# A change to a kernel

A Trainium2 kernel in raw Bass. Each change is traced through the code before it is run; then its result is given, and at the end why.

## The inputs

The reference program's inputs, by name, type and shape:

~~~text
x: float32 [4, 512, 512]
ctx_1024: float32 [4, 512, 256]
g_xattn: float32 [1]
g_ffn: float32 [1]
L0_xattn_in_proj_w: float32 [512, 256]
L0_xattn_conv_w: float32 [512, 4]
L0_xattn_conv_b: float32 [512]
L0_xattn_x_proj_w: float32 [48, 512]
L0_xattn_dt_proj_w: float32 [512, 16]
L0_xattn_dt_proj_b: float32 [512]
L0_xattn_A_log: float32 [512, 16]
L0_xattn_D: float32 [512]
L0_ffn_w_ln1: float32 [512]
L0_ffn_wq: float32 [512, 512]
L0_ffn_bq: float32 [512]
L0_ffn_wk: float32 [512, 512]
L0_ffn_bk: float32 [512]
L0_ffn_wv: float32 [512, 512]
L0_ffn_bv: float32 [512]
L0_ffn_wo: float32 [512, 512]
L0_ffn_w_ln2: float32 [512]
L0_ffn_w_router: float32 [512, 8]
L0_ffn_w_gate_e: float32 [8, 512, 352]
L0_ffn_w_up_e: float32 [8, 512, 352]
L0_ffn_w_down_e: float32 [8, 352, 512]
L0_ffn_w_sh_gate: float32 [512, 1408]
L0_ffn_w_sh_up: float32 [512, 1408]
L0_ffn_w_sh_down: float32 [1408, 512]
L0_ffn_w_sh_eg: float32 [512, 1]
~~~

## The kernel

This version passes the check below. Parts that the changes do not touch are left out, as marked.

~~~python
import numpy as np
from contextlib import ExitStack
import concourse.bass as bass
from concourse import mybir
B, L, H = 4, 512, 512
DC = 256
DI, NS, DR = 512, 16, 16
TAPS = 4
NH, HD = 16, 32
NE, EI = 8, 352
NU = 12
P = 128
T4 = L // P
KC = H // P
HB = 2
TH = HB * T4
CW = [128, 128, 96]
NCH = len(CW)
NG = HB
GW = KC * 2 * EI
DW = NCH * H
ROUTE = 10
MASKED = -3.0e38
def build(nc, x_in, ctx_in, gates_in, w_in_in, chan_in, xproj_in, dtproj_in, watt_in, bqk_in,
# ... lines 25 to 29 left out
    ds = bass.ds
    SCALE = float(HD) ** -0.5
    ctx = ExitStack()
    with ctx:
        def sem(name):
            return ctx.enter_context(nc.semaphore(name))
# ... lines 36 to 40 left out
        xs = keep("xs", [P, B * T4, H])
        ident = keep("ident", [P, P])
# ... lines 43 to 45 left out
        chan = keep("chan", [P, T4, TAPS + 3 + NS])
        aneg = keep("aneg", [P, T4, NS])
        gates = keep("gates", [P, 2])
        tg = keep("tg", [P, 4])
        tgq = keep("tgq", [P, 1])
        mhalf, eps5, eps6, mone, perh = [keep(n, [P, T4]) for n in ("mhalf", "eps5", "eps6", "mone", "perh")]
        tick = keep("tick", [P, 1])
        wln = keep("wln", [P, 2, KC])
        cmb = keep("cmb", [P, B * T4, NU])
# ... lines 55 to 57 left out
        wah = mid("wah", [P, KC, 4 * H], f32r)
        wal = mid("wal", [P, KC, 4 * H], f32r)
# ... lines 60 to 95 left out
        h1h = att("h1h", [P, KC, L], f32r)
        h1l = att("h1l", [P, KC, L], f32r)
        QK = att("QK", [P, 2 * T4, L])
        V = att("V", [P, T4, H])
# ... lines 100 to 105 stand in the diff
        ri = att("ri", [P, T4, NH])
        cn = att("cn", [P, H])
        cth = att("cth", [P, KC, P], f32r)
        ctl = att("ctl", [P, KC, P], f32r)
# ... lines 110 to 126 left out
        exa = arena(s3)
        wgr = exa("wgr", [P, GW])
        wdr = exa("wdr", [P, DW])
        wgh = exa("wgh", [P, KC, 2 * EI], f32r)
        wgl = exa("wgl", [P, KC, 2 * EI], f32r)
        wdh = exa("wdh", [P, NCH, H], f32r)
        wdl = exa("wdl", [P, NCH, H], f32r)
        fah = exa("fah", [P, NCH, HB * L], f32r)
        fal = exa("fal", [P, NCH, HB * L], f32r)
# ... lines 136 to 141 stand in the diff
        A45 = pb("A45", [P, 2, L])
        A67 = pb("A67", [P, 2, L])
        bank = [t[:, k, :] for t in (A01, A23, A45, A67) for k in range(2)]
        Q = bank[0:4]
        DA = bank[4:6]
        HT = bank[6:8]
        SB = [A01, A23]
# ... lines 149 to 154 stand in the diff
        consts = sem("consts")
        scanw_in = [sem(f"scan_weights_loaded{h}") for h in range(2)]
        ddiag_s = sem("ddiag_made")
        rows_made = sem("rows_of_constants_made")
        z_bn, z_mv, z_norm, z_n, z_t, z_done = [sem("z_" + n) for n in
                                                ("stats", "meanvar", "norm", "normed", "tanh", "done")]
        xp_mm, cv_init, cv_tap, u_t, u_done = [sem(n) for n in
                                               ("inproj_ready", "conv_started", "conv_tap", "u_tanh", "u_done")]
        xd_mm, xd_ready, b_stored = sem("xdbl_product"), sem("xdbl_ready"), sem("b_stored")
        bb_in = [sem("b_rows_loaded0"), sem("b_rows_loaded1")]
        ct_mm, ct_ready = sem("c_transposed"), sem("c_ready")
        dt_mm, dt_abs, dt_rel, dt_e, dt_l, dl_done, du_done = [sem("delta_" + n) for n in
                                                               ("product", "abs", "relu", "exp", "log", "done", "times_u")]
        yi_mm, yi_done, zT_ready = sem("du_term_product"), sem("y_started"), sem("z_transposed")
        dA_ready, gb_ready, scan_done = sem("decay_ready"), sem("input_ready"), sem("scan_done")
        hT_ready, y_acc, y_z, x1_done = sem("states_transposed"), sem("y_added"), sem("y_gated"), sem("x1_done")
        wraw_in, wah_done, wal_done = sem("att_weights_loaded"), sem("att_weights_hi"), sem("att_weights_lo")
# ... lines 172 to 187 left out
        gt, gt_e, gt_t, att_done = sem("gating_step"), sem("gating_exp"), sem("gating_tanh"), sem("attention_done")
        wg_in, wd_in = sem("gate_up_loaded"), sem("down_loaded")
        wgh_s, wgl_s, wdh_s, wdl_s = sem("gate_up_hi"), sem("gate_up_lo"), sem("down_hi"), sem("down_lo")
# ... lines 191 to 196 stand in the diff
        C_SC = 8
        C_HT = 8
        C_YA = 4
        C_GB = 4
        C_WL = 1
        C_DA = 8
        C2 = 2
        C1 = 1
# ... lines 205 to 216 stand in the diff
            e.wait_ge(h2l_kept, T4 * HB * (half + 1))
        def experts_ended(e, half):
            e.wait_ge(d_acc, NU * TH * (half + 1) + C_DA)
        @block.sync
        def _(sp):
# ... lines 222 to 227 left out
            def scan_stage(half):
                if half:
                    experts_ended(sp, half - 1)
                sp.dma_start(cT[:], ctx_in[half]).then_inc(ctx_in_s[half], 16)
                for dst, src in ((w_in[:], w_in_in), (xproj[:], xproj_in), (dtproj[:], dtproj_in)):
                    sp.dma_start(dst, src).then_inc(scanw_in[half], 16)
                if half == 0:
                    load_consts()
                    for h in range(2):
                        sp.dma_start(xs[:, h * TH:(h + 1) * TH, :], x_in[h]).then_inc(x_in_s[h], 16)
                with sp.Fori(HB * half, HB * half + HB) as g:
                    for c in range(KC // HB):
                        sp.wait_ge(wal_done, (KC // HB) * g + c + C_WL)
                        sp.dma_start(wraw[:], watt_in[:, (g - HB * half) * (KC // HB) + c, :]
                                     ).then_inc(wraw_in, 16)
                    sp.wait_ge(xd_ready, g + 1)
                    sp.dma_start(b_scratch[g], xd[DR:DR + NS, :]).then_inc(b_stored, 16)
                    with sp.Fori(0, NS // NL) as i:
                        sp.wait_ge(b_stored, 16 * g + 16 + C_BST)
                        for s in range(2):
                            sp.wait_ge(gb_ready, NS * g + NL * i + 2 * s - 2 + C_GB)
                            sp.dma_start(BB[:, s], b_scratch[g, ds(NL * i + 2 * s, 2), :]
                                         .partition_broadcast(P)).then_inc(bb_in[s], 16)
            def attention_stage(half):
                scan_ended(sp, half)
# ... lines 253 to 270 stand in the diff
        @block.tensor
        def _(pe):
            pe.sem_inc(hT_ready, C_HT)
# ... lines 274 to 284 left out
            def scan_stage(half):
# ... lines 286 to 290 left out
                with pe.Fori(HB * half, HB * half + HB) as g:
# ... lines 292 to 328 left out
                    with pe.Fori(0, NS // NL) as i:
                        for n in range(NL):
                            step = NS * g + NL * i + n
                            pe.wait_ge(scan_done, T4 * step + T4 + C_SC)
                            for tt in range(T4):
                                pe.wait_ge(y_acc, T4 * step + tt - 1 + C_YA)
                                for et in range(T4):
                                    mm = nc.tensor.transpose(HT[tt % 2][:, et * P:(et + 1) * P],
                                                             HS[:, n % 2, et, tt * P:(tt + 1) * P], ident[:])
                                mm.then_inc(hT_ready, 1)
            def attention_stage(half):
                scan_ended(pe, half)
# ... lines 341 to 346 stand in the diff
                    pe.wait_ge(a_hp, T4 * g + T4)
                    for k in range(KC):
                        for tt in range(T4):
                            mm = nc.tensor.transpose(bank[k][:, tt * P:(tt + 1) * P],
# ... lines 351 to 374 left out
                    def scores(u):
                        i, hpair = divmod(u, NH // 2)
                        W = P * (i + 1)
# ... lines 378 to 449 left out
                            finish(u // 8 - 1, (1, 2, 4, 6).index(u % 8))
                    weigh(31)
                    for step in range(4):
# ... lines 453 to 471 stand in the diff
                            pe.wait_ge(f_al, NG * NCH * k + NCH * (tt // T4 + 1) + C2)
                        pe.wait_ge(d_acc, TH * k + tt - 1 + C_DA)
                        split_product(FD[tt % 2],
# ... lines 475 to 482 stand in the diff
        def _(act):
            for s in (qb_ready, ex_done, f_ah):
                act.sem_inc(s, C2)
# ... lines 486 to 497 left out
            def scan_stage(half):
# ... lines 499 to 501 left out
                with act.Fori(HB * half, HB * half + HB) as g:
# ... lines 503 to 544 left out
                    with act.Fori(0, NS // NL) as i:
                        for n in range(NL):
                            step = NS * g + NL * i + n
                            for et in range(T4):
                                act.wait_ge(scan_done, T4 * step + et - 1 + C_SC)
                                nc.scalar.activation(DA[et % 2], DL[:, et, :], ACT.Exp,
                                                     scale=aneg[:, et, ds(NL * i + n, 1)]).then_inc(dA_ready, 1)
            def attention_stage(half):
# ... lines 553 to 558 stand in the diff
                    act.wait_ge(att_done, g + C1)
                    for tt in range(T4):
                        nc.scalar.activation(XL[:, tt, :], xs[:, ds(T4 * g + tt, 1), :], ACT.Identity,
                                             bias=ast[:, 2, tt:tt + 1], scale=ast[:, 1, tt:tt + 1]
# ... lines 563 to 577 left out
                    def probs(u):
                        i, hpair = divmod(u, NH // 2)
                        W = P * (i + 1)
# ... lines 581 to 588 left out
                    def copy_even(u):
                        W = P * (u // (NH // 2) + 1)
# ... lines 591 to 618 left out
                    for step in range(3):
                        finish(3, step)
                    act.wait_ge(gt, GT * g + 2)
                    nc.scalar.activation(pr[:, 1], pr[:, 0], ACT.Exp).then_inc(gt_e, 1)
# ... lines 623 to 656 stand in the diff
        def _(dve):
            dve.sem_inc(x1_done, C_X1)
            dve.sem_inc(scan_done, C_SC)
            dve.sem_inc(y_acc, C_YA)
# ... lines 661 to 666 stand in the diff
                for t in range(T4):
                    nc.vector.bn_stats(six[:, t, :], rows[:, ds(T4 * g + t, 1), :]).then_inc(s_six, 1)
                dve.wait_ge(s_six, (T4 + 1) * g + T4)
                nc.vector.memset(tick[:], 0.0).then_inc(s_six, 1)
                for t in range(T4):
                    nc.vector.bn_aggr(two[:, t, :], six[:, t, :]).then_inc(s_two, 1)
            def scan_stage(half):
# ... lines 674 to 681 left out
                with dve.Fori(HB * half, HB * half + HB) as g:
# ... lines 683 to 729 left out
                    for tt in range(T4):
                        dve.wait_ge(y_z, T4 * g + tt + 1)
                        nc.vector.scalar_tensor_tensor(xs[:, ds(T4 * g + tt, 1), :], YA[:, tt, :], tg[:, 2:3],
                                                       xs[:, ds(T4 * g + tt, 1), :], ALU.mult, ALU.add
                                                       ).then_inc(x1_done, 1)
            def attention_stage(half):
                scan_ended(dve, half)
# ... lines 737 to 742 stand in the diff
                    for k in range(KC):
                        dve.wait_ge(h1_hi, KC * g + k + 1)
                        nc.vector.scalar_tensor_tensor(h1l[:, k, :], bank[k], wln[:, 0, k:k + 1],
# ... lines 746 to 759 left out
                    def row_max(u):
                        W = P * (u // (NH // 2) + 1)
# ... lines 762 to 767 left out
                    def copy_odd(u):
                        W = P * (u // (NH // 2) + 1)
# ... lines 770 to 842 left out
                    step_(nc.vector.tensor_scalar(cmb[:, ds(T4 * g, T4), 0:NE], cc[:, 0], tg[:, 3:4], None, ALU.mult))
                    nc.vector.tensor_copy(cmb[:, ds(T4 * g, T4), NE:NU],
                                          gs[:, 0, :].unsqueeze(2).broadcast_to([P, T4, NU - NE])
# ... lines 846 to 854 stand in the diff
                        nc.vector.scalar_tensor_tensor(fp[rows, s % 2, :], ft[rows, s % 2, :], 1.0,
                                                       FG[s % 2][rows, :], ALU.add, ALU.mult).then_inc(f_p, 1)
                        dve.wait_ge(f_p, S0 + s + 1 + C2)
                        dve.wait_ge(f_ah, S0 + s - 1 + C2)
# ... lines 859 to 878 stand in the diff
            pool.sem_inc(wgl_s, C1)
            pool.sem_inc(wdl_s, C1)
            for row, value in ((mhalf, -0.5), (eps5, 1e-5), (eps6, 1e-6), (mone, -1.0), (perh, 1.0 / H)):
                nc.gpsimd.memset(row[:], value).then_inc(rows_made, 1)
            pool.wait_ge(rows_made, 5)
            def scan_stage(half):
                if half:
                    experts_ended(pool, half - 1)
                with pool.Fori(HB * half, HB * half + HB) as g:
                    pool.wait_ge(z_mv, T4 * g + T4)
                    nc.gpsimd.tensor_tensor(zst[:, 0, :], mv[:, :, 1], eps5[:], ALU.add).then_inc(z_norm, 1)
                    pool.wait_ge(z_norm, 4 * g + 1)
                    nc.gpsimd.tensor_tensor(zst[:, 1, :], zst[:, 0, :], mhalf[:], ALU.pow).then_inc(z_norm, 1)
                    pool.wait_ge(z_norm, 4 * g + 2)
                    nc.gpsimd.tensor_tensor(zst[:, 2, :], mv[:, :, 0], zst[:, 1, :], ALU.mult).then_inc(z_norm, 1)
                    pool.wait_ge(z_norm, 4 * g + 3)
                    nc.gpsimd.tensor_tensor(zst[:, 3, :], zst[:, 2, :], mone[:], ALU.mult).then_inc(z_norm, 1)
                    for c in range(KC // HB):
                        q = (KC // HB) * g + c
                        pool.wait_ge(wah_done, q + 1)
                        k = (g - HB * half) * (KC // HB) + c
                        nc.gpsimd.tensor_tensor(wal[:, ds(k, 1), :], wraw[:].unsqueeze(1),
                                                wah[:, ds(k, 1), :].bitcast(f32),
                                                ALU.subtract).then_inc(wal_done, 1)
                    with pool.Fori(0, NS // NL) as i:
                        pool.wait_ge(du_done, g + 1)
                        pool.wait_ge(yi_done, T4 * g + T4)
                        for n in range(NL):
                            step = NS * g + NL * i + n
                            if n % 2 == 0:
                                pool.wait_ge(bb_in[n // 2], 16 * ((NS // NL) * g + i + 1))
                            pool.wait_ge(scan_done, T4 * step - T4 + C_SC)
                            nc.gpsimd.tensor_tensor(GB[:, n % 2], DU[:],
                                                    BB[:, n // 2, n % 2, :].unsqueeze(1).broadcast_to([P, T4, L]),
                                                    ALU.mult).then_inc(gb_ready, 1)
            def attention_stage(half):
                scan_ended(pool, half)
                pool.wait_ge(attc_in[half], 80)
                with pool.Fori(HB * half, HB * half + HB) as g:
# ... lines 918 to 935 left out
                    for i in range(T4):
# ... lines 937 to 947 left out
                        nc.gpsimd.tensor_tensor(h2l[:, :, ds((g - HB * half) * L + i * P, P)], hw[:],
                                                cth[:].bitcast(f32), ALU.subtract).then_inc(h2l_kept, 1)
                        nc.gpsimd.tensor_tensor(ctl[:], hw[:], cth[:].bitcast(f32), ALU.subtract
# ... lines 951 to 973 stand in the diff
    a = {k: np.asarray(v) for k, v in inputs.items()}
    f = np.float32
    def rows(w, k):
# ... lines 977 to 979 left out
    chan = np.concatenate([a["L0_xattn_conv_w"], a["L0_xattn_conv_b"][:, None], a["L0_xattn_dt_proj_b"][:, None],
                           a["L0_xattn_D"][:, None], a["L0_xattn_A_log"]], axis=1)
# ... lines 982 to 1021 left out
    b_scratch = nc.dram_tensor("b_scratch", (B, NS, L), mybir.dt.float32).ap()
# ... lines 1023 to 1026 left out
~~~

## The check

Each version is built for the chip and then run in the instruction-level simulator with its race detector on. The run must end, and the outputs must be finite and agree with the reference within bounds. A version can fail by a data race, a semaphore race, a deadlock, NaN or inf, wrong values, a read of memory that it has not written, or a refusal by the build. The simulator fills memory that was never written with NaN and refuses most reads of bytes that still belong to an earlier tile.

## Change 1, to the kernel above

~~~diff
--- before.py
+++ after.py
@@ -100,6 +100,7 @@
         EX = att("EX", [P, 2, 2, L])
         PT = att("PT", [P, 2, 2, L])
         QB, RC, RS = EX[:, 0], EX[:, 1], PT[:, 0]
+        wagain = [t[:].rearrange("p a b l -> p (a b l)") for t in (EX, PT)]
         nm = att("nm", [P, 2, 2])
         nb = att("nb", [P, 2, 2])
         rs = att("rs", [P, T4, NH])
@@ -136,6 +137,23 @@
         ft = exa("ft", [P, 2, L])
         fp = exa("fp", [P, 2, L])
         fa = exa("fa", [P, 2, L])
+        ew_in = exa("ew_in", [P, DC // P, DI])
+        exproj = exa("exproj", [P, T4, DR + 2 * NS])
+        edtproj = exa("edtproj", [DR, DI])
+        eddiag = exa("eddiag", [P, T4, P])
+        ecT = exa("ecT", [P, HB, DC // P, L])
+        eDL = exa("eDL", [P, T4, L])
+        eDU = exa("eDU", [P, T4, L])
+        eZS = exa("eZS", [P, T4, L])
+        eYA = exa("eYA", [P, T4, L])
+        eHS = exa("eHS", [P, 2, L])
+        eGB = exa("eGB", [P, 2, L])
+        exd = exa("exd", [DR + 2 * NS, L])
+        eCt = exa("eCt", [P, T4, NS])
+        eBB = exa("eBB", [P, 2, L])
+        ebn = exa("ebn", [P, T4, 6])
+        emv = exa("emv", [P, T4, 2])
+        ezst = exa("ezst", [P, 4, T4])
         s3.close()
         A01 = pb("A01", [P, 2, L])
         A23 = pb("A23", [P, 2, L])
@@ -149,6 +167,11 @@
         PB = A45
         CX, WK = bank[6], bank[7]
         FG, FU, FD = bank[0:2], bank[2:4], bank[4:6]
+        EB = bank[6:8]
+        UQ = NU // HB
+        UP = 2
+        UN = UQ - UP
+        SU = 16
         const_in = sem("const_in")
         x_in_s = [sem(f"x_loaded{h}") for h in range(2)]
         ctx_in_s = [sem(f"ctx_loaded{h}") for h in range(2)]
@@ -191,6 +214,12 @@
         gu_mm, f_t, f_p, f_a, f_ah, f_al = [sem(n) for n in
                                             ("gate_up_product", "gate_tanh", "gate_done", "act_ready", "act_hi", "act_lo")]
         d_mm, d_acc, stored = sem("down_product"), sem("down_added"), sem("out_stored")
+        z_t4, z_d4, u_t4, u_d4 = [sem(n) for n in ("z_tanh_part", "z_done_part", "u_tanh_part", "u_done_part")]
+        gb4, y4 = sem("input_part_ready"), sem("y_part_added")
+        watt_in_s = [sem("att_weights_loaded_even"), sem("att_weights_loaded_odd")]
+        wah2, wal2 = sem("att_weights_hi_again"), sem("att_weights_lo_again")
+        C_G4 = 8
+        C4 = 4
         C_X1 = 4
         C_BST = 16
         C_ZT = 1
@@ -205,12 +234,34 @@
         NL = 4
         GT = 27
         block = ctx.enter_context(nc.Block())
+        def beside(unit, before, step, after):
+            def run(e, prepare=None):
+                for g in range(HB, B):
+                    k0 = UQ * (g - HB)
+                    for n in range(UP):
+                        unit(k0 + n, lambda j, *late, n=n: before(g, SU * n + j, *late))
+                    prepare and prepare(g)
+                    last = g == B - 1
+                    with e.Fori(0, UN - last) as i:
+                        unit(i + (k0 + UP), lambda j, *late: step(g, i, j, *late))
+                    if last:
+                        unit(k0 + UQ - 1, lambda j, *late: step(g, UN - 1, j, *late), more=False)
+                    after(g)
+            return run
+        def nth(g, i, j):
+            return T4 * NS * g + SU * i + j
+        def column(i, j):
+            n = i * (SU // T4) + j // T4
+            return slice(n, n + 1) if isinstance(n, int) else ds(n, 1)
         def wait_apart(e, what, value):
             e.wait_ge(const_in, 96)
             e.wait_ge(what, value)
         def scan_ended(e, half):
             e.wait_ge(x1_done, T4 * HB * (half + 1) + C_X1)
-            e.wait_ge(wal_done, KC * (half + 1) + C_WL)
+            if half:
+                experts_ended(e, half - 1)
+            else:
+                e.wait_ge(wal_done, KC + C_WL)
         def attention_ended(e, half):
             e.wait_ge(att_done, HB * (half + 1) + C1)
             e.wait_ge(h2h_kept, T4 * HB * (half + 1))
@@ -253,18 +304,45 @@
                 for dst, src in ((bqk[:], bqk_in), (bvb[:], bv_in.partition_broadcast(P)),
                                  (rope[:], rope_in), (perm[:], perm_in), (rtw[:], route_in)):
                     sp.dma_start(dst, src).then_inc(attc_in[half], 16)
+                if half:
+                    for c in range(KC):
+                        if c >= 2:
+                            sp.wait_ge(wal2, c - 1)
+                        sp.dma_start(wagain[c % 2], watt_in[:, c, :]).then_inc(watt_in_s[c % 2], 16)
             def expert_stage(half):
                 attention_ended(sp, half)
-                with sp.Fori(NU * half, NU * half + NU) as k:
-                    u = k - NU * half
-                    sp.wait_ge(wgl_s, k + C1)
-                    sp.dma_start(wgr[:], wffn_in[u, :, 0:GW]).then_inc(wg_in, 16)
-                    sp.wait_ge(wdl_s, k + C1)
-                    sp.dma_start(wdr[:], wffn_in[u, :, GW:GW + DW]).then_inc(wd_in, 16)
+                K0 = NU * half
+                def unit(k):
+                    sp.wait_ge(wgl_s, KC * k + C1)
+                    sp.dma_start(wgr[:], wffn_in[k - K0, :, 0:GW]).then_inc(wg_in, 16)
+                    sp.wait_ge(wdl_s, NCH * k + C1)
+                    sp.dma_start(wdr[:], wffn_in[k - K0, :, GW:GW + DW]).then_inc(wd_in, 16)
+                if half:
+                    with sp.Fori(K0, K0 + NU) as k:
+                        unit(k)
+                else:
+                    sp.dma_start(wgr[:], wffn_in[0, :, 0:GW]).then_inc(wg_in, 16)
+                    sp.dma_start(wdr[:], wffn_in[0, :, GW:GW + DW]).then_inc(wd_in, 16)
+                    sp.dma_start(ecT[:], ctx_in[1]).then_inc(ctx_in_s[1], 16)
+                    for dst, src in ((ew_in[:], w_in_in), (exproj[:], xproj_in), (edtproj[:], dtproj_in)):
+                        sp.dma_start(dst, src).then_inc(scanw_in[1], 16)
+                    for g in range(HB, B):
+                        for k in range(UQ * (g - HB), UQ * (g - HB) + UP):
+                            if k:
+                                unit(k)
+                        sp.wait_ge(xd_ready, g + 1)
+                        sp.dma_start(b_scratch[g], exd[DR:DR + NS, :]).then_inc(b_stored, 16)
+                        sp.wait_ge(b_stored, 16 * g + 16 + C_BST)
+                        with sp.Fori(0, UN) as i:
+                            unit(i + (UQ * (g - HB) + UP))
+                            for n in range(SU // T4):
+                                sp.wait_ge(gb4, T4 * NS * (g - HB) + SU * i + T4 * (n - 2) + T4 + C_G4)
+                                sp.dma_start(eBB[:, n % 2, :], b_scratch[g, ds(4 * i + n, 1), :]
+                                             .partition_broadcast(P)).then_inc(bb_in[n % 2], 16)
                 experts_ended(sp, half)
                 sp.dma_start(out[half], xs[:, half * TH:(half + 1) * TH, :]).then_inc(stored, 16)
+            scan_stage(0)
             for half in range(2):
-                scan_stage(half)
                 attention_stage(half)
                 expert_stage(half)
             sp.wait_ge(stored, 32)
@@ -341,6 +419,8 @@
                 pe.wait_ge(attc_in[half], 80)
                 pe.wait_ge(consts, 7)
                 pe.wait_ge(rt_split, 2 * (half + 1))
+                if half:
+                    pe.wait_ge(wal2, KC)
                 with pe.Fori(HB * half, HB * half + HB) as g:
                     U0 = 32 * g
                     pe.wait_ge(att_done, g + C1)
@@ -453,19 +533,21 @@
                         finish(3, step)
             def expert_stage(half):
                 attention_ended(pe, half)
-                with pe.Fori(NU * half, NU * half + NU) as k:
-                    pe.wait_ge(wgh_s, k + 1)
-                    pe.wait_ge(wgl_s, k + 1 + C1)
+                def unit(k, place=lambda j: None, more=True):
+                    pe.wait_ge(wgh_s, KC * k + KC)
+                    pe.wait_ge(wgl_s, KC * k + KC + C1)
                     for s in range(NG * NCH):
                         grp, c = divmod(s, NCH)
                         pe.wait_ge(f_a, NG * NCH * k + s - 1 + C2)
-                        for o, bk in ((0, FG), (EI, FU)):
+                        for j, o, bk in ((0, 0, FG), (1, EI, FU)):
                             mm = split_product(bk[s % 2][0:CW[c], :],
                                                [lambda j, w=w: w[:, j, o + c * P:o + c * P + CW[c]] for w in (wgh, wgl)],
                                                [lambda j, w=w: w[:, j, grp * L:(grp + 1) * L] for w in (h2h, h2l)], KC)
-                        mm.then_inc(gu_mm, 1)
-                    pe.wait_ge(wdh_s, k + 1)
-                    pe.wait_ge(wdl_s, k + 1 + C1)
+                            if j:
+                                mm.then_inc(gu_mm, 1)
+                            place(2 * s + j)
+                    pe.wait_ge(wdh_s, NCH * k + NCH)
+                    pe.wait_ge(wdl_s, NCH * k + NCH + C1)
                     for tt in range(TH):
                         if tt % T4 == 0:
                             pe.wait_ge(f_ah, NG * NCH * k + NCH * (tt // T4 + 1) + C2)
@@ -475,8 +557,82 @@
                                       [lambda c, w=w: w[0:CW[c], c, tt * P:(tt + 1) * P] for w in (fah, fal)],
                                       [lambda c, w=w: w[0:CW[c], c, :] for w in (wdh, wdl)], NCH
                                       ).then_inc(d_mm, 1)
+                        if tt % 2 == 0:
+                            place(2 * NG * NCH + tt // 2)
+                def before(g, j):
+                    if j in (0, 2, 4, 6):
+                        et = j // 2
+                        if et == 0:
+                            pe.wait_ge(x1_done, T4 * g + C_X1)
+                        if et >= 2:
+                            pe.wait_ge(cv_tap, 12 * g + 3 * (et - 2) + 3)
+                        for k in range(DC // P):
+                            mm = nc.tensor.matmul(EB[et % 2], ew_in[:, k, et * P:(et + 1) * P],
+                                                  ecT[:, g - HB, k, :], start=(k == 0), stop=(k == DC // P - 1))
+                        mm.then_inc(xp_mm, 1)
+                    if j == 12:
+                        pe.wait_ge(u_d4, T4 * (g - HB) + T4)
+                        for et in range(T4):
+                            mm = nc.tensor.matmul(EB[0][0:DR + 2 * NS, :], exproj[:, et, :], eDU[:, et, :],
+                                                  start=(et == 0), stop=(et == T4 - 1))
+                        mm.then_inc(xd_mm, 1)
+                    if j == 13:
+                        wait_apart(pe, xd_ready, g + 1)
+                        n3 = DR + 2 * NS
+                        for tt in range(T4):
+                            mm = nc.tensor.transpose(EB[1][:, tt * n3:(tt + 1) * n3],
+                                                     exd[:, tt * P:(tt + 1) * P], ident[0:n3, 0:n3])
+                        mm.then_inc(ct_mm, 1)
+                    if j in (15, 17, 19, 21):
+                        et = (j - 15) // 2
+                        if et == 1:
+                            pe.wait_ge(ct_ready, g + 1)
+                        if et >= 2:
+                            pe.wait_ge(dt_abs, T4 * g + et - 1)
+                            pe.wait_ge(dt_rel, T4 * g + et - 1)
+                        nc.tensor.matmul(EB[et % 2], edtproj[:, et * P:(et + 1) * P], exd[0:DR, :],
+                                         start=True, stop=True).then_inc(dt_mm, 1)
+                    if j in (26, 27, 28, 29):
+                        tt = j - 26
+                        if tt == 0:
+                            pe.wait_ge(dt_abs, T4 * g + T4)
+                            pe.wait_ge(dt_rel, T4 * g + T4)
+                        if tt >= 2:
+                            pe.wait_ge(yi_done, T4 * g + tt - 1)
+                        for et in range(T4):
+                            mm = nc.tensor.matmul(EB[tt % 2][:, et * P:(et + 1) * P],
+                                                  eDU[:, et, tt * P:(tt + 1) * P], eddiag[:, et, :],
+                                                  start=True, stop=True)
+                        mm.then_inc(yi_mm, 1)
+                def step(g, i, j):
+                    q = nth(g, i, j)
+                    pe.wait_ge(scan_done, q + 1 + C_SC)
+                    pe.wait_ge(y4, q - T4 * NS * HB + C4)
+                    for tt in range(T4):
+                        mm = nc.tensor.transpose(EB[1][:, tt * P:(tt + 1) * P],
+                                                 eHS[:, j % 2, tt * P:(tt + 1) * P], ident[:])
+                    mm.then_inc(hT_ready, 1)
+                def after(g):
+                    for tt in range(T4):
+                        if tt == 0:
+                            pe.wait_ge(scan_done, T4 * NS * (g + 1) + C_SC)
+                            pe.wait_ge(y4, T4 * NS * (g + 1 - HB) + C4)
+                        if tt >= 2:
+                            pe.wait_ge(y_z, T4 * g + tt - 1)
+                        for rt in range(T4):
+                            mm = nc.tensor.transpose(EB[tt % 2][:, rt * P:(rt + 1) * P],
+                                                     eZS[:, rt, tt * P:(tt + 1) * P], ident[:])
+                        mm.then_inc(zT_ready, 1)
+                if half:
+                    with pe.Fori(NU, 2 * NU) as k:
+                        unit(k)
+                else:
+                    pe.wait_ge(ctx_in_s[1], 16)
+                    pe.wait_ge(scanw_in[1], 48)
+                    pe.wait_ge(ddiag_s, 2 * T4)
+                    beside(unit, before, step, after)(pe)
+            scan_stage(0)
             for half in range(2):
-                scan_stage(half)
                 attention_stage(half)
                 expert_stage(half)
         @block.scalar
@@ -553,6 +709,10 @@
                 scan_ended(act, half)
                 act.wait_ge(attc_in[half], 80)
                 nc.scalar.activation(rth[:], rtw[:], ACT.Copy).then_inc(rt_split, 1)
+                if half:
+                    for c in range(KC):
+                        act.wait_ge(watt_in_s[c % 2], 16 * (c // 2 + 1))
+                        nc.scalar.activation(wah[:, c, :], wagain[c % 2], ACT.Copy).then_inc(wah2, 1)
                 with act.Fori(HB * half, HB * half + HB) as g:
                     U0 = 32 * g
                     act.wait_ge(a_norm, 8 * g + 8)
@@ -623,34 +783,107 @@
                     nc.scalar.activation(gs[:, 3, :], lg[:, :, NE], ACT.Tanh, scale=0.5).then_inc(gt_t, 1)
             def expert_stage(half):
                 attention_ended(act, half)
-                with act.Fori(NU * half, NU * half + NU) as k:
+                def split(k, c):
+                    if c == 0:
+                        act.wait_ge(wg_in, 16 * k + 16)
+                        act.wait_ge(gu_mm, NG * NCH * k + C1)
+                    nc.scalar.activation(wgh[:, c, :], wgr[:, c * 2 * EI:(c + 1) * 2 * EI], ACT.Copy
+                                         ).then_inc(wgh_s, 1)
+                def unit(k, place=lambda j: None, more=True):
                     S0 = NG * NCH * k
-                    act.wait_ge(wg_in, 16 * k + 16)
-                    act.wait_ge(gu_mm, S0 + C1)
-                    nc.scalar.activation(wgh[:], wgr[:].rearrange("p (k n) -> p k n", k=KC), ACT.Copy
-                                         ).then_inc(wgh_s, 1)
+                    def tanh(s):
+                        act.wait_ge(gu_mm, S0 + s + 1 + C1)
+                        act.wait_ge(f_p, S0 + s - 1 + C2)
+                        nc.scalar.activation(ft[0:CW[s % NCH], s % 2, :], FG[s % 2][0:CW[s % NCH], :], ACT.Tanh,
+                                             scale=0.5).then_inc(f_t, 1)
                     def round_act(s):
                         grp, c = divmod(s, NCH)
                         act.wait_ge(f_a, S0 + s + 1 + C2)
                         nc.scalar.activation(fah[0:CW[c], c, grp * L:(grp + 1) * L], fa[0:CW[c], s % 2, :],
                                              ACT.Copy).then_inc(f_ah, 1)
-                    for s in range(NG * NCH):
-                        c = s % NCH
-                        act.wait_ge(gu_mm, S0 + s + 1 + C1)
-                        act.wait_ge(f_p, S0 + s - 1 + C2)
-                        nc.scalar.activation(ft[0:CW[c], s % 2, :], FG[s % 2][0:CW[c], :], ACT.Tanh, scale=0.5
-                                             ).then_inc(f_t, 1)
+                    for s in range(NG * NCH + 1):
+                        place(2 * s)
+                        if s:
+                            tanh(s - 1)
+                        if s < NG * NCH:
+                            place(2 * s + 1)
                         if s:
                             round_act(s - 1)
-                        if s == 1:
-                            act.wait_ge(wd_in, 16 * k + 16)
-                            act.wait_ge(d_mm, TH * k + C1)
-                            nc.scalar.activation(wdh[:], wdr[:].rearrange("p (c n) -> p c n", c=NCH), ACT.Copy
+                        if 1 <= s <= NCH:
+                            c = s - 1
+                            if c == 0:
+                                act.wait_ge(wd_in, 16 * k + 16)
+                                act.wait_ge(d_mm, TH * k + C1)
+                            nc.scalar.activation(wdh[:, c, :], wdr[:, c * H:(c + 1) * H], ACT.Copy
                                                  ).then_inc(wdh_s, 1)
-                    round_act(NG * NCH - 1)
+                    for c in range(KC):
+                        if more:
+                            split(k + 1, c)
+                        if c < KC - 1:
+                            place(2 * NG * NCH + 1 + c)
+                def before(g, j):
+                    if j in (2, 4, 6, 8):
+                        et = j // 2 - 1
+                        act.wait_ge(xp_mm, T4 * g + et + 1)
+                        nc.scalar.activation(eDL[:, et, :], EB[et % 2], ACT.Identity,
+                                             bias=chan[:, et, TAPS:TAPS + 1],
+                                             scale=chan[:, et, TAPS - 1:TAPS]).then_inc(cv_init, 1)
+                    if j in (4, 6, 8, 10):
+                        et = j // 2 - 2
+                        act.wait_ge(cv_tap, 12 * g + 3 * et + 3)
+                        nc.scalar.activation(eYA[:, et, :], eDL[:, et, :], ACT.Tanh, scale=0.5).then_inc(u_t4, 1)
+                    if j in (7, 9):
+                        act.wait_ge(z_norm, 4 * g + 4)
+                        for rt in (j - 7, j - 6):
+                            nc.scalar.activation(eZS[:, rt, :], xs[:, T4 * g + rt, :], ACT.Identity,
+                                                 bias=ezst[:, 3, rt:rt + 1], scale=ezst[:, 1, rt:rt + 1]
+                                                 ).then_inc(z_n, 1)
+                    if j in (12, 14):
+                        act.wait_ge(z_n, T4 * g + T4)
+                        act.wait_ge(u_d4, T4 * (g - HB) + T4)
+                        nc.scalar.activation(eYA[:, j - 12:j - 10, :], eZS[:, j - 12:j - 10, :], ACT.Tanh,
+                                             scale=0.5).then_inc(z_t4, 1)
+                    if j == 13:
+                        act.wait_ge(xd_mm, g + 1)
+                        act.wait_ge(b_stored, 16 * g + C_BST)
+                        nc.scalar.activation(exd[:], EB[0][0:DR + 2 * NS, :], ACT.Copy, scale=0.5
+                                             ).then_inc(xd_ready, 1)
+                    if j == 15:
+                        act.wait_ge(ct_mm, g + 1)
+                        n3 = DR + 2 * NS
+                        nc.scalar.activation(eCt[:], EB[1][:, 0:T4 * n3].rearrange("p (t n) -> p t n", n=n3)
+                                             [:, :, DR + NS:n3], ACT.Copy).then_inc(ct_ready, 1)
+                    if j in (17, 19, 21, 23):
+                        et = (j - 17) // 2
+                        act.wait_ge(dt_mm, T4 * g + et + 1)
+                        act.wait_ge(z_d4, 2 * (g - HB) + 2)
+                        nc.scalar.activation(eYA[:, et, :], EB[et % 2], ACT.Abs,
+                                             bias=chan[:, et, TAPS + 1:TAPS + 2]).then_inc(dt_abs, 1)
+                    if j == 24:
+                        act.wait_ge(dt_abs, T4 * g + T4)
+                        nc.scalar.activation(eYA[:], eYA[:], ACT.Exp, scale=-1.0).then_inc(dt_e, 1)
+                    if j == 25:
+                        act.wait_ge(dt_e, g + 1)
+                        nc.scalar.activation(eYA[:], eYA[:], ACT.Ln, bias=1.0).then_inc(dt_l, 1)
+                def first(g):
+                    act.wait_ge(dl_done, g + 1)
+                    act.wait_ge(yi_done, T4 * g + T4)
+                def step(g, i, j):
+                    q = nth(g, i, j)
+                    act.wait_ge(scan_done, q + C_SC)
+                    nc.scalar.activation(EB[0], eDL[:, j % T4, :], ACT.Exp,
+                                         scale=aneg[:, j % T4, column(i, j)]).then_inc(dA_ready, 1)
+                for c in range(KC):
+                    split(NU * half, c)
+                if half:
+                    with act.Fori(NU, 2 * NU - 1) as k:
+                        unit(k)
+                    unit(2 * NU - 1, more=False)
+                else:
+                    beside(unit, before, step, lambda g: None)(act, first)
             make_consts()
+            scan_stage(0)
             for half in range(2):
-                scan_stage(half)
                 attention_stage(half)
                 expert_stage(half)
         @block.vector
@@ -661,6 +894,7 @@
             dve.sem_inc(d_acc, C_DA)
             for s in (rope_s, qk_done, f_p, f_a):
                 dve.sem_inc(s, C2)
+            dve.sem_inc(y4, C4)
             for s in (pt_b, cn_done, lg_done, att_done):
                 dve.sem_inc(s, C1)
             def stats(rows, six, two, s_six, s_two, g):
@@ -737,6 +971,11 @@
                 dve.wait_ge(attc_in[half], 80)
                 dve.wait_ge(rt_split, 2 * half + 1)
                 nc.vector.tensor_tensor(rtl[:], rtw[:], rth[:].bitcast(f32), ALU.subtract).then_inc(rt_split, 1)
+                if half:
+                    for c in range(KC):
+                        dve.wait_ge(wah2, c + 1)
+                        nc.vector.tensor_tensor(wal[:, c, :], wagain[c % 2], wah[:, c, :].bitcast(f32),
+                                                ALU.subtract).then_inc(wal2, 1)
                 with dve.Fori(HB * half, HB * half + HB) as g:
                     U0 = 32 * g
                     stats(xs, abn, amv, a_bn, a_mv, g)
@@ -846,9 +1085,9 @@
                                           ).then_inc(att_done, 1)
             def expert_stage(half):
                 attention_ended(dve, half)
-                with dve.Fori(NU * half, NU * half + NU) as k:
+                def unit(k, place=lambda j, late=False: None, more=True):
                     S0 = NG * NCH * k
-                    for s in range(NG * NCH):
+                    def act_of(s):
                         rows = slice(0, CW[s % NCH])
                         dve.wait_ge(f_t, S0 + s + 1)
                         dve.wait_ge(f_a, S0 + s - 1 + C2)
@@ -859,20 +1098,131 @@
                         dve.wait_ge(f_al, S0 + s - 1 + C2)
                         nc.vector.tensor_tensor(fa[rows, s % 2, :], FU[s % 2][rows, :], fp[rows, s % 2, :],
                                                 ALU.mult).then_inc(f_a, 1)
-                    for tt in range(TH):
+                    def add(tt):
                         dve.wait_ge(d_mm, TH * k + tt + 1 + C1)
                         dve.wait_ge(d_acc, TH * k + tt - TH + 1 + C_DA)
+                        w = k - NU * half
+                        w = slice(w, w + 1) if isinstance(w, int) else ds(w, 1)
                         nc.vector.scalar_tensor_tensor(xs[:, TH * half + tt, :], FD[tt % 2],
-                                                       cmb[:, TH * half + tt, ds(k - NU * half, 1)],
+                                                       cmb[:, TH * half + tt, w],
                                                        xs[:, TH * half + tt, :], ALU.mult, ALU.add
                                                        ).then_inc(d_acc, 1)
+                    for s in range(NG * NCH):
+                        place(2 * s)
+                        if s:
+                            act_of(s - 1)
+                            place(2 * s - 1, True)
+                        place(2 * s + 1)
+                        place(2 * s, True)
+                    D0 = 2 * NG * NCH
+                    place(D0)
+                    act_of(NG * NCH - 1)
+                    place(D0 - 1, True)
+                    add(0)
+                    place(D0, True)
+                    for n in range(1, T4):
+                        place(D0 + n)
+                        add(2 * n - 1)
+                        add(2 * n)
+                        place(D0 + n, True)
+                    add(TH - 1)
+                def before(g, j, late=False):
+                    if not late:
+                        return
+                    if j < 2:
+                        for t in (2 * j, 2 * j + 1):
+                            nc.vector.bn_stats(ebn[:, t, :], xs[:, T4 * g + t, :]).then_inc(z_bn, 1)
+                    if j == 3:
+                        dve.wait_ge(z_bn, (T4 + 1) * g + T4)
+                        nc.vector.memset(tick[:], 0.0).then_inc(z_bn, 1)
+                        for t in range(T4):
+                            nc.vector.bn_aggr(emv[:, t, :], ebn[:, t, :]).then_inc(z_mv, 1)
+                    if j in (2, 4, 6, 8):
+                        et = j // 2 - 1
+                        dve.wait_ge(cv_init, T4 * g + et + 1)
+                        for sh in range(1, TAPS):
+                            if sh > 1:
+                                dve.wait_ge(cv_tap, 12 * g + 3 * et + sh - 1)
+                            tap = TAPS - 1 - sh
+                            nc.vector.scalar_tensor_tensor(eDL[:, et, sh:L], EB[et % 2][:, 0:L - sh],
+                                                           chan[:, et, tap:tap + 1], eDL[:, et, sh:L],
+                                                           ALU.mult, ALU.add).then_inc(cv_tap, 1)
+                    if j in (4, 6, 8, 10):
+                        et = j // 2 - 2
+                        dve.wait_ge(u_t4, T4 * (g - HB) + et + 1)
+                        nc.vector.scalar_tensor_tensor(eDU[:, et, :], eYA[:, et, :], 1.0, eDL[:, et, :],
+                                                       ALU.add, ALU.mult).then_inc(u_d4, 1)
+                    if j in (13, 15):
+                        dve.wait_ge(z_t4, 2 * (g - HB) + (j - 13) // 2 + 1)
+                        r = slice(j - 13, j - 11)
+                        nc.vector.scalar_tensor_tensor(eZS[:, r, :], eYA[:, r, :], 1.0, eZS[:, r, :],
+                                                       ALU.add, ALU.mult).then_inc(z_d4, 1)
+                    if j in (17, 19, 21, 23):
+                        et = (j - 17) // 2
+                        dve.wait_ge(dt_mm, T4 * g + et + 1)
+                        nc.vector.tensor_scalar(eDL[:, et, :], EB[et % 2], chan[:, et, TAPS + 1:TAPS + 2], 0.0,
+                                                ALU.add, ALU.max).then_inc(dt_rel, 1)
+                    if j == 26:
+                        dve.wait_ge(dt_l, g + 1)
+                        nc.vector.tensor_tensor(eDL[:], eDL[:], eYA[:], ALU.add).then_inc(dl_done, 1)
+                        dve.wait_ge(dl_done, g + 1)
+                    if j in (27, 28, 29, 30):
+                        tt = j - 27
+                        dve.wait_ge(yi_mm, T4 * g + tt + 1)
+                        nc.vector.tensor_copy(eYA[:, tt, :], EB[tt % 2]).then_inc(yi_done, 1)
+                    if j == 31:
+                        nc.vector.scalar_tensor_tensor(eDU[:], eDU[:], 0.5, eDL[:], ALU.mult, ALU.mult
+                                                       ).then_inc(du_done, 1)
+                def step(g, i, j, late=False):
+                    q = nth(g, i, j)
+                    r = q - T4 * NS * HB
+                    if not late:
+                        dve.wait_ge(gb4, r + 1 + C_G4)
+                        dve.wait_ge(dA_ready, q + 1)
+                        dve.wait_ge(hT_ready, q - 1 + C_HT)
+                        nc.vector.tensor_tensor_scan(eHS[:, j % 2, :], EB[0], eGB[:, j % 2, :],
+                                                     0.0, ALU.mult, ALU.add).then_inc(scan_done, 1)
+                    else:
+                        dve.wait_ge(hT_ready, q + 1 + C_HT)
+                        dve.wait_ge(y4, r - T4 + 1 + C4)
+                        et = j % T4
+                        for tt in range(T4):
+                            ins = nc.vector.scalar_tensor_tensor(eYA[:, tt, et * P:(et + 1) * P],
+                                                                 EB[1][:, tt * P:(tt + 1) * P],
+                                                                 eCt[:, tt, column(i, j)],
+                                                                 eYA[:, tt, et * P:(et + 1) * P],
+                                                                 ALU.mult, ALU.add)
+                        ins.then_inc(y4, 1)
+                def first(g):
+                    dve.wait_ge(yi_done, T4 * g + T4)
+                    dve.wait_ge(du_done, g + 1)
+                def after(g):
+                    dve.wait_ge(y4, T4 * NS * (g + 1 - HB) + C4)
+                    for tt in range(T4):
+                        dve.wait_ge(zT_ready, T4 * g + tt + 1 + C_ZT)
+                        nc.vector.tensor_tensor(eYA[:, tt, :], EB[tt % 2], eYA[:, tt, :], ALU.mult
+                                                ).then_inc(y_z, 1)
+                    for tt in range(T4):
+                        dve.wait_ge(y_z, T4 * g + tt + 1)
+                        nc.vector.scalar_tensor_tensor(xs[:, T4 * g + tt, :], eYA[:, tt, :], tg[:, 2:3],
+                                                       xs[:, T4 * g + tt, :], ALU.mult, ALU.add
+                                                       ).then_inc(x1_done, 1)
+                if half:
+                    with dve.Fori(NU, 2 * NU) as k:
+                        unit(k)
+                else:
+                    for et in range(T4):
+                        nc.vector.tensor_scalar(eddiag[:, et, :], ident[:], chan[:, et, TAPS + 2:TAPS + 3], 0.5,
+                                                ALU.mult, ALU.mult).then_inc(ddiag_s, 1)
+                    beside(unit, before, step, after)(dve, first)
+            scan_stage(0)
             for half in range(2):
-                scan_stage(half)
                 attention_stage(half)
                 expert_stage(half)
         @block.gpsimd
         def _(pool):
             pool.sem_inc(gb_ready, C_GB)
+            pool.sem_inc(gb4, C_G4)
             pool.sem_inc(wal_done, C_WL)
             pool.sem_inc(rope_c, C2)
             pool.sem_inc(f_al, C2)
@@ -951,23 +1301,65 @@
                                                 ).then_inc(h2l_done, 1)
             def expert_stage(half):
                 attention_ended(pool, half)
-                with pool.Fori(NU * half, NU * half + NU) as k:
+                def split(k, c):
+                    pool.wait_ge(wgh_s, KC * k + c + 1)
+                    nc.gpsimd.tensor_tensor(wgl[:, c, :], wgr[:, c * 2 * EI:(c + 1) * 2 * EI],
+                                            wgh[:, c, :].bitcast(f32), ALU.subtract).then_inc(wgl_s, 1)
+                def unit(k, place=lambda j: None, more=True):
                     S0 = NG * NCH * k
-                    pool.wait_ge(wgh_s, k + 1)
-                    nc.gpsimd.tensor_tensor(wgl[:], wgr[:].rearrange("p (k n) -> p k n", k=KC),
-                                            wgh[:].bitcast(f32), ALU.subtract).then_inc(wgl_s, 1)
-                    for s in range(NG * NCH):
+                    def rest(s):
                         grp, c = divmod(s, NCH)
                         pool.wait_ge(f_ah, S0 + s + 1 + C2)
                         cols = slice(grp * L, (grp + 1) * L)
                         nc.gpsimd.tensor_tensor(fal[0:CW[c], c, cols], fa[0:CW[c], s % 2, :],
                                                 fah[0:CW[c], c, cols].bitcast(f32), ALU.subtract).then_inc(f_al, 1)
-                        if s == 1:
-                            pool.wait_ge(wdh_s, k + 1)
-                            nc.gpsimd.tensor_tensor(wdl[:], wdr[:].rearrange("p (c n) -> p c n", c=NCH),
-                                                    wdh[:].bitcast(f32), ALU.subtract).then_inc(wdl_s, 1)
+                    for s in range(NG * NCH + 1):
+                        place(2 * s)
+                        if s < NG * NCH:
+                            place(2 * s + 1)
+                        if s:
+                            rest(s - 1)
+                        if 1 <= s <= NCH:
+                            c = s - 1
+                            pool.wait_ge(wdh_s, NCH * k + c + 1)
+                            nc.gpsimd.tensor_tensor(wdl[:, c, :], wdr[:, c * H:(c + 1) * H],
+                                                    wdh[:, c, :].bitcast(f32), ALU.subtract).then_inc(wdl_s, 1)
+                    for c in range(KC):
+                        if c < KC - 1:
+                            place(2 * NG * NCH + 1 + c)
+                        if more:
+                            split(k + 1, c)
+                def before(g, j):
+                    if j == 5:
+                        pool.wait_ge(z_mv, T4 * g + T4)
+                        nc.gpsimd.tensor_tensor(ezst[:, 0, :], emv[:, :, 1], eps5[:], ALU.add).then_inc(z_norm, 1)
+                        pool.wait_ge(z_norm, 4 * g + 1)
+                        nc.gpsimd.tensor_tensor(ezst[:, 1, :], ezst[:, 0, :], mhalf[:], ALU.pow).then_inc(z_norm, 1)
+                        pool.wait_ge(z_norm, 4 * g + 2)
+                        nc.gpsimd.tensor_tensor(ezst[:, 2, :], emv[:, :, 0], ezst[:, 1, :], ALU.mult
+                                                ).then_inc(z_norm, 1)
+                        pool.wait_ge(z_norm, 4 * g + 3)
+                        nc.gpsimd.tensor_tensor(ezst[:, 3, :], ezst[:, 2, :], mone[:], ALU.mult).then_inc(z_norm, 1)
+                def first(g):
+                    pool.wait_ge(du_done, g + 1)
+                def step(g, i, j):
+                    q = nth(g, i, j)
+                    if j % T4 == 0:
+                        n = j // T4
+                        pool.wait_ge(bb_in[n % 2], 16 * (HB * (NS // NL) + (NS // 2) * (g - HB) + n // 2 + 1) + 32 * i)
+                    pool.wait_ge(scan_done, q - 1 + C_SC)
+                    nc.gpsimd.tensor_tensor(eGB[:, j % 2, :], eDU[:, j % T4, :], eBB[:, (j // T4) % 2, :], ALU.mult
+                                            ).then_inc(gb4, 1)
+                for c in range(KC):
+                    split(NU * half, c)
+                if half:
+                    with pool.Fori(NU, 2 * NU - 1) as k:
+                        unit(k)
+                    unit(2 * NU - 1, more=False)
+                else:
+                    beside(unit, before, step, lambda g: None)(pool, first)
+            scan_stage(0)
             for half in range(2):
-                scan_stage(half)
                 attention_stage(half)
                 expert_stage(half)
 def host_layout(inputs):
~~~

### Trace

1. Hunks in order.
- `wagain` views EX and PT as two [P, 2048] buffers.
- Seventeen `e*` tiles join arena s3. `EB = bank[6:8]`. UQ=6, UP=2, UN=4, SU=16. New semaphores with C_G4=8, C4=4.
- `beside`, `nth` and `column` are added; `scan_ended(1)` now waits for `experts_ended(0)`.
- SP reloads attention weights for half 1. Expert loads are interleaved with `ecT`, `ew_in`, `exd` and `eBB` traffic.
- PE, ACT, DVE and Pool expert units take 16 places each; the weight splits count per chunk (KC, NCH).
- `scan_stage` is called only with 0; half 1's scan runs inside `expert_stage(0)`.

2. Space, in bytes per partition.
- Old s3 tiles: 3×11264 + 3×6144 + 2×12288 + 3×4096 = 89088.
- New ones: 4096+768+2048+2048+8192 + 4×8192 + 2×4096 + 2048+256+4096+96+32+64 = 64704. The arena becomes 153792.
- `xs` is 32768. `h2h` and `h2l`, indexed over KC × 1024 columns, take 32768 together. The sum is 219328, plus about 2 KiB of small kept tiles in the printed lines.
- The Trainium skill gives 224 KiB (229376) active on trn2, and about 208 KiB (212992) once a 16 KiB software-descriptor scratch is taken. The sum fits the first and exceeds the second by 6336.
- Every printed DMA is issued from `sp`, the hardware path, which needs no such ring. Whether `nc` reserves the scratch is set in lines left out. This is an open risk, not a shown fault.

3. Do the places match on every engine?
- PE calls `place(2 * s + j)` for 0..11, then `12 + tt//2` for 12..15.
- ACT and Pool call 0..12 in the loop, then 13, 14, 15.
- DVE calls 0, 1, 0 late, 2, 1 late, ..., 15, 15 late.
- Each has 16, and 4 units × 16 = 64 = T4·NS. `column(i, j)` gives state 4i + j//4, so 0..15. For g=3, three looped units and unit 11 with i=3 cover the rest.

4. Recurrence counts. Half 0 leaves scan_done at 128+8, hT_ready at 128+8 and dA_ready at 128; q starts at 128.
- ACT at q=128 waits `scan_done, q + C_SC` = 136, met. It writes EB[0], and dA_ready becomes 129.
- Pool waits `scan_done, q - 1 + C_SC` = 135, so slot j%2 of `eGB` is free; gb4 becomes 9.
- DVE waits gb4 ≥ 9, dA_ready ≥ 129 and hT_ready ≥ 135. It scans; scan_done becomes 137.
- PE waits 137 and y4 ≥ 4, and writes EB[1]; hT_ready becomes 137. The late part waits 137 and raises y4 to 5.
- At q=150, PE needs y4 ≥ 26, which is late part 149 done. At q=255, it needs y4 ≥ 131, late part 254.
- The late part reuses the same `eYA` columns every four places and waits `r - T4 + 1 + C4`, the previous writer. This closes.

5. `eBB` and `bb_in`. Half 0 gives each semaphore 8 × 16 = 128.
- For g=2, i=0, Pool's n=0 wait is 16·(8+0+0+1) = 144, the first new load; n=2 waits 160. With i=1, n=0: 176. For g=3, i=3, n=3: 16·(8+8+1+1)+96 = 384 = 128+16·16.
- SP's load n=2 waits gb4 ≥ 4+8 at i=0, all four reads of state 0. Loads on one semaphore never overlap.

6. Can the prelude hang?
- PE j=12 needs four `u_d4`; DVE's late j=10 gives the last after `act_of(4)`, whose gate product PE has already issued. ACT j=13 then gives `xd_ready`.
- Before ACT reaches j=13 it runs `split(k + 1, 0)`, needing the next weights. SP issues `unit(1)` before waiting for `xd_ready`, and at g=3 it issues 6 and 7 first.
- PE j=19 needs `dt_rel` of et=0, from DVE's late place 17, which follows `act_of(0)`; that needs only gate product 0. PE j=26 needs ACT 23 and DVE late 23. DVE 27 needs yi_mm from PE 26. ACT 25 precedes DVE late 26.
- In the loop, SP waits for state 1's products (places 4..7) before the next weights, which ACT wants only at a unit's end. No cycle appears.

7. PSUM reuse.
- Experts use banks 0..5; EB is 6 and 7, last used by attention and guarded by `attention_ended`.
- Input products at et ≥ 2 wait for the last tap two tiles back, and taps follow `cv_init`. At g=3, `x1_done` ≥ 16 means the earlier `y_z` reads are done.
- ACT's Abs and DVE's add-max read one EB bank, both after `dt_mm`. The Trainium skill says concurrent ScalarE and VectorE reads of one bank and quadrant collide on the chip. In memory contents this is read against read, so no byte changes. It is a bank-conflict risk only where the two reads are unordered.

8. Writers and readers of the new tiles.
- `eYA` passes from tanh(u) to tanh(z) after `u_d4`, to Abs after both `z_d4`, to Exp and Ln through `dt_abs` and `dt_e`, then to the yi copies after `dl_done`.
- The final `eDU` scaling is at 31, after all yi_mm. `first` holds ACT and Pool until then.
- `eZS` has four `z_n` before its tanh. PE reads it after the last late part, which follows `z_d4` on DVE.
- ezst for g=3 waits on `z_mv`, which DVE raises after finishing g=2.
- Scan inputs and the late operation each have one PSUM tensor; the other tensor is in SBUF. Pool touches SBUF only.

9. Expert splits. PE waits KC·k+4 and NCH·k+3. SP reuses `wgr` at KC·k+1, after Pool's last chunk read. ACT overwrites `wgh` after `gu_mm` for all six products. For k=1 these are 5 and 7: consistent.

10. Half 1 weights. SP chunk 2 waits wal2 ≥ 1, so EX is free. ACT and DVE fill `wah` and `wal` after `scan_ended(1)`, hence after the experts. PE waits wal2 ≥ 4.

11. Which waits left with `scan_stage(1)`? `ctx_in_s[1]`, `scanw_in[1]` and `ddiag_s` are waited on anew by PE. No new line waits for `x_in_s[1]`, although DVE's `bn_stats(ebn[:, t, :], xs[:, T4 * g + t, :])` is the first new read of that load. The load is issued at the very start, but that orders nothing by itself. Whether DVE's `scan_stage(0)` waits for both loads lies in lines 674 to 681, left out. This stays open as a possible data race.

12. Ranking. The build limit would be met first (step 2), then the `x_in_s[1]` read (step 11), then the bank reads (step 7). Each depends on unseen lines or is read against read. All printed counters and reuse waits close. The riskiest new access that can be settled is PE's overwrite of EB[1], closed by `pe.wait_ge(y4, q - T4 * NS * HB + C4)`. The forecast is a narrow pass.

Verdict before the run: it passes the check (chance of passing: 50 in 100).

### Result

The version passed the check.

## Why change 1 passed

A near version deadlocked:

~~~text
DeadlockException: Deadlock detected!
simulate(): machine quiescent with 53 timeline(s) still parked — deadlock:
  core 0 I-11639: parked on SemWait { wait: SyncWait { sync_type: semaphore, id: 208, ant_name: Some("act_hi"), wait_mode: sem_ge_imm, wait_value: Some(8), wait_reg: None }, receive_overhead_ns: 35 }
  core 0 I-157: parked on SemWait { wait: SyncWait { sync_type: semaphore, id: 122, ant_name: Some("xdbl_ready"), wait_mode: sem_ge_imm, wait_value: Some(3), wait_reg: None }, receive_overhead_ns: 0 }
[cut]
~~~

From that version to this one:

~~~diff
--- before.py
+++ after.py
@@ -1148,6 +1148,6 @@
                                                            chan[:, et, tap:tap + 1], eDL[:, et, sh:L],
                                                            ALU.mult, ALU.add).then_inc(cv_tap, 1)
-                    if j in (5, 7, 9, 11):
-                        et = (j - 5) // 2
+                    if j in (4, 6, 8, 10):
+                        et = j // 2 - 2
                         dve.wait_ge(u_t4, T4 * (g - HB) + et + 1)
                         nc.vector.scalar_tensor_tensor(eDU[:, et, :], eYA[:, et, :], 1.0, eDL[:, et, :],
~~~

The tightest place is the first unit of each half-1 batch. ACT's `place(12)` runs before `tanh(5)`. At j == 12 it waits `act.wait_ge(u_d4, T4 * (g - HB) + T4)`. The fourth `u_d4` must therefore not depend on `tanh(5)`.

`if j in (4, 6, 8, 10):` keeps it so. DVE's late 10 follows `act_of(4)`, which needs only up to `tanh(4)` from ACT. ACT runs `tanh(4)`, and its own j=10 tanh giving `u_t4`, before reaching place 12.

In the near version the fourth `u_d4` stands at late 11. DVE calls that after `act_of(5)`, which waits `f_t` from `tanh(5)`. ACT waits for DVE and DVE for ACT. PE's j=12 also waits on `u_d4`.

The message fits. `act_hi` at 8 is 5 + 1 + C2, likely Pool's `rest(5)` in unit 0. `xdbl_ready` at 3 is g + 1 for g=2, likely SP before storing `exd`. The two printed waits are downstream; the ACT and DVE waits are not in the uncut lines.

The deciding rule comes from the code: each engine issues its places in program order, so a wait must not precede the instruction that its increment depends on.

The trace in hindsight. The forecast was right. Step 6 decided it only in part: it placed DVE's late 10 after `act_of(4)` and checked PE j=12, but omitted ACT's own `u_d4` wait at place 12, ahead of `tanh(5)`.

Step 6 is false in "needs only gate product 0": `act_of(0)` also waits `f_t` from ACT's `tanh(0)`. Step 8 is false in "`first` holds ACT and Pool until then": ACT's `first` waits `dl_done` and `yi_done`, not `du_done`, so the scaling of `eDU` does not hold ACT.

The pass settles step 2's space doubt, and for the checker steps 7 and 11. Step 7's same-bank reads by ACT and DVE are still in the passing version, but they are ordered: each Abs stands before the `tanh` whose `f_t` DVE's `act_of` waits for ahead of its add-max. Steps 2 and 11 rested on left-out lines.

To carry over. When one engine's work is spread over numbered places of another loop, compare on every engine that waits which loop instructions stand before the wait, and before the increment that meets it.
